# Pairwise bilinear field interactions, layer normalisation and a three-layer tower

A Trainium2 kernel in raw Bass, and a series of changes to it. Each change is traced through the code, then its result is given.

The kernel handles 2048 samples in 8 chunks of 256, with 40 fields packed into 10 blocks of four. For each block the tensor engine brings the embeddings into `turn_ps`, by one-hot look-up for blocks 0 and 1 and by transposing gathered rows for the rest; the scalar engine splits them into high and low parts, and the sync engine sends the parts through `x_spill` into `x_a`. Each chunk then runs 55 groups: the tensor engine forms tiles from `w_a` and `x_a`, the vector engine multiplies them by `xt`, and the tensor engine sums the products into `h_ps`. The normalisation and tower of one chunk run inside the next chunk's groups (the last chunk's run after its own groups), and the first three blocks of the next chunk are prepared near the end of the current one. Counting semaphores alone order the engines and the transfers.

## The inputs

The reference program's inputs, by name, type and shape:

~~~text
dense_ctx: float32 [2048, 16]
ids: int32 [2048, 40]
tbl_0: float32 [125000, 32]
tbl_1: float32 [12500, 32]
tbl_2: float32 [1250, 32]
tbl_3: float32 [125000, 32]
tbl_4: float32 [125000, 32]
tbl_5: float32 [1000, 32]
tbl_6: float32 [125000, 32]
tbl_7: float32 [1250, 32]
tbl_8: float32 [1250, 32]
tbl_9: float32 [12500, 32]
tbl_10: float32 [1000, 32]
tbl_11: float32 [1000, 32]
tbl_12: float32 [12500, 32]
tbl_13: float32 [125000, 32]
tbl_14: float32 [1000, 32]
tbl_15: float32 [1250, 32]
tbl_16: float32 [1250, 32]
tbl_17: float32 [125000, 32]
tbl_18: float32 [125000, 32]
tbl_19: float32 [1250, 32]
tbl_20: float32 [1000, 32]
tbl_21: float32 [1000, 32]
tbl_22: float32 [12500, 32]
tbl_23: float32 [1000, 32]
tbl_24: float32 [1250, 32]
tbl_25: float32 [12500, 32]
tbl_26: float32 [12500, 32]
tbl_27: float32 [1250, 32]
tbl_28: float32 [12500, 32]
tbl_29: float32 [1000, 32]
tbl_30: float32 [1000, 32]
tbl_31: float32 [1000, 32]
tbl_32: float32 [1000, 32]
tbl_33: float32 [1250, 32]
tbl_34: float32 [1000, 32]
tbl_35: float32 [1000, 32]
tbl_36: float32 [1000, 32]
tbl_37: float32 [1000, 32]
tbl_38: float32 [1000, 32]
tbl_39: float32 [1000, 32]
W_top1: float32 [32, 512]
b_top1: float32 [512]
W_top2: float32 [512, 256]
b_top2: float32 [256]
W_top3: float32 [256, 1]
L0_rec_W: float32 [780, 32, 32]
L0_rec_dense_w: float32 [780, 16]
L0_rec_dense_b: float32 [16]
L0_rec_gamma: float32 [16]
L0_rec_beta: float32 [16]
~~~

## The kernel

This version passes the check below.

~~~python
from contextlib import ExitStack
import concourse.bass as bass
from concourse import mybir
F32 = mybir.dt.float32
F32R = mybir.dt.float32r
F16 = mybir.dt.float16
BF16 = mybir.dt.bfloat16
I32 = mybir.dt.int32
ALU = mybir.AluOpType
ACT = mybir.ActivationFunctionType
AX_X = mybir.AxisListType.X
P = 128
BATCH = 2048
FIELDS = 40
E = 32
D = 16
CH = 256
NCH = BATCH // CH
BT = CH // P
R = P // E
NC = FIELDS // R
H1, H2 = 512, 256
K1 = H1 // P
K2 = H2 // P
LN_EPS = 1e-3
GROUPS = [(c, a, R if a < c else R - 1) for c in range(NC) for a in range(c + 1)]
NG = len(GROUPS)
TILE0 = [sum(n for _, _, n in GROUPS[:g]) for g in range(NG + 1)]
NT = TILE0[-1]
STEP_START = [c * (c + 1) // 2 for c in range(NC + 1)]
LOOKED = 2
SMALL = (5, 10, 11, 14, 20, 21, 23, 29)
ORDER = SMALL + tuple(f for f in range(FIELDS) if f not in SMALL)
TABLE = 1000
KT = 8
KP = TABLE // KT
HT = KT // 2
FETCHED = NC - LOOKED
T_SLOTS = 3
Q_SLOTS = 3
XT_SLOT = [0, 1, 2, 3, 0, 1, 2, 0, 1, 3]
XT_SLOTS = max(XT_SLOT) + 1
ROW_SLOTS = 4
LAG = 2
W_PIECES = [(0, 3), (3, 5), (5, 6), (6, 7), (7, 8), (8, 9), (9, 10)]
W_TILES = [(TILE0[STEP_START[c0]], TILE0[STEP_START[c1]]) for c0, c1 in W_PIECES]
LOOK_AT = {33 + t: (0, t) for t in range(KT)} | {42 + t: (1, t) for t in range(KT)}
MASK_AT = {g - 1: at for g, at in LOOK_AT.items()}
TURN_AT = {40: 0, 49: 1, 51: 2, 0: 3, 3: 4, 9: 5, 15: 6, 21: 7, 28: 8, 31: 9}
HIGH_AT = {g + 1: c for g, c in TURN_AT.items()}
AHEAD = 3
TOWER_AT = {5: "sum", 17: "turn", 18: 0, 19: 1, 20: 2, 23: 3, 24: "wide0", 26: "wide1", 27: "last"}
NORM_AT = 7
def build(nc, ids, small_ids, iota_in, ctx_in, W_in, dw_in, w1_in, w2_in, w3_in, b2_in, rows_in, ident_in, sel_in, *rest):
    tables, out = rest[:FIELDS], rest[FIELDS]
    with ExitStack() as ctx:
        def sb(name, shape, dt):
            return ctx.enter_context(nc.sbuf_tensor(name, shape, dt))
        def sem(name):
            return ctx.enter_context(nc.semaphore(name))
        w_a = sb("w_a", [P, NT * P], F32R)
        x_a = sb("x_a", [P, NC, R, CH], F32R)
        dw = sb("dw", [P, NT, D], F32)
        q_buf = sb("q_buf", [P, Q_SLOTS, R, CH], F32)
        xt = sb("xt", [P, XT_SLOTS, CH], F32)
        rows = sb("rows", [P, ROW_SLOTS, BT, P], F32)
        parts = sb("parts", [P, 2, 2, CH], F32R)
        ids_all = sb("ids_all", [P, NCH, FETCHED * R * BT], I32)
        look_w = sb("look_w", [P, KT, 3, P], BF16)
        iota = sb("iota", [P, KT], F32)
        ident = sb("ident", [P, P], F32)
        neg_ident = sb("neg_ident", [P, P], F32R)
        sel = sb("sel", [P, D], F32)
        w1 = sb("w1", [E + 1, H1], F32)
        w2 = sb("w2", [P, K1, H2], F32)
        w3 = sb("w3", [P, K2], F32)
        b2 = sb("b2", [P, K2], F32)
        row_consts = sb("row_consts", [P, 3, D], F32)
        h_sb = sb("h_sb", [P, BT, D], F32)
        sq = sb("sq", [P, BT, D], F32)
        stat = sb("stat", [P, 3, BT], F32)
        zc = sb("zc", [P, BT, P], F32)
        zct = sb("zct", [E + 1, CH], F32)
        hid1 = sb("hid1", [P, K1, CH], F32)
        hid2 = sb("hid2", [P, K2, CH], F32)
        h_parts = hid2[:, 0, :]
        y_sb = zct[0:1, :]
        masks = hid1[:, :, :].rearrange("p k b -> p (k b)").bitcast(BF16).rearrange("p (s c) -> p s c", s=2)
        ids16 = hid2[:, :, :].rearrange("p k b -> p (k b)").bitcast(F16)
        raw_tables = [x[:, :, :].rearrange("p k b -> p (k b)") for x in (hid1, w2)]
        raw_ids = xt[0:NCH * LOOKED * R, 0, :].bitcast(I32)
        part_ids = xt[0:NCH * LOOKED * R, 1, 0:CH // 2].bitcast(F16)
        w_raw = q_buf[:, :, :, :].rearrange("p g r b -> p (g r b)").rearrange("p (s c) -> p s c", s=2)
        w_stage = w_a[:, NT * P // 2:].rearrange("p (s c) -> p s c", s=2)
        t_ps = ctx.enter_context(nc.psum_tensor("t_ps", [P, T_SLOTS, R, CH], F32))
        side_ps = ctx.enter_context(nc.psum_tensor("side_ps", [P, 2, CH], F32))
        h_ps = ctx.enter_context(nc.psum_tensor("h_ps", [P, CH], F32))
        turn_ps = side_ps[:, 0, :]
        tower_ps = side_ps[:, 1, :]
        w_parts = [nc.dram_tensor(f"w_parts{n}", [2, P, (t1 - t0) * E], F32, kind="Internal").ap()
                   for n, (t0, t1) in enumerate(W_TILES)]
        tables_split = nc.dram_tensor("tables_split", [LOOKED, KP, KT * 3 * P], BF16, kind="Internal").ap()
        ids_small = nc.dram_tensor("ids_small", [NCH * LOOKED, R * CH], F16, kind="Internal").ap()
        x_spill = nc.dram_tensor("x_spill", [2, 2, E, R, CH], F32, kind="Internal").ap()
        ids_in = sem("ids_in")
        consts_in = sem("consts_in")
        ident_loaded, dw_loaded = sem("ident_loaded"), sem("dw_loaded")
        raw_in = [sem(f"raw_in{n}") for n in range(len(W_PIECES))]
        w_high_ready, w_split = sem("w_high_ready"), sem("w_split")
        w_written = [sem(f"w_written{n}") for n in range(len(W_PIECES))]
        w_in = [sem(f"w_in{n}") for n in range(len(W_PIECES))]
        neg_made, zc_filled, h_cleared = sem("neg_made"), sem("zc_filled"), sem("h_cleared")
        tables_in = [sem(f"tables_in{n}") for n in range(LOOKED)]
        tables_high, tables_rest, tables_mid = sem("tables_high"), sem("tables_rest"), sem("tables_mid")
        tables_low = sem("tables_low")
        tables_out = [sem(f"tables_out{n}") for n in range(LOOKED)]
        iota_loaded, small_in, small_ready, small_out = (sem("iota_loaded"), sem("small_in"), sem("small_ready"),
                                                         sem("small_out"))
        ids16_loaded, mask_ready, looked_up = sem("ids16_loaded"), sem("mask_ready"), sem("looked_up")
        half_loaded = [sem(f"half_loaded{n}") for n in range(2)]
        gathered = [sem(f"gathered{n}") for n in range(ROW_SLOTS)]
        turned, xt_ready, high_ready = sem("turned"), sem("xt_ready"), sem("high_ready")
        less_high, parts_ready = sem("less_high"), sem("parts_ready")
        spilled = [sem(f"spilled{n}") for n in range(2)]
        x_stacked = [sem(f"x_stacked{n}") for n in range(2)]
        t_ready, multiplied, summed = sem("t_ready"), sem("multiplied"), sem("summed")
        h_taken, sum_ready = sem("h_taken"), sem("sum_ready")
        ln_step, var_ready, dev_ready, z_ready = sem("ln_step"), sem("var_ready"), sem("dev_ready"), sem("z_ready")
        ctx_loaded, z_turned, zct_ready = sem("ctx_loaded"), sem("z_turned"), sem("zct_ready")
        lay1, act1, lay2, act2, lay3 = sem("lay1"), sem("act1"), sem("lay2"), sem("act2"), sem("lay3")
        y_taken, y_stored = sem("y_taken"), sem("y_stored")
        block = ctx.enter_context(nc.Block())
        NORM_STEPS = 8
        PER_SLOT = FETCHED // ROW_SLOTS * R * BT * 16
        def by_part(c):
            return raw_tables[c][0:KP, :].rearrange("p (r t e) -> p r t e", r=R, t=KT)
        def split_tables(s):
            return look_w[0:KP, :, s, :].rearrange("p t (r e) -> p r t e", r=R)
        @block.sync
        def _(sp):
            def load_ctx(k):
                sp.dma_start(zc[:, :, D:2 * D], ctx_in[k]).then_inc(ctx_loaded, 16)
            def store_y(k):
                sp.wait_ge(y_taken, k + 1)
                sp.dma_start(out[k * CH:(k + 1) * CH, :].rearrange("b o -> o b"), y_sb).then_inc(y_stored, 16)
            def send_block(k, c):
                m, n = c % 2, k * NC + c
                sp.wait_ge(parts_ready, n + 1)
                if n >= 2:
                    sp.wait_ge(x_stacked[m], 32 * (n // 2))
                for r in range(R):
                    sp.dma_start(x_spill[m, :, :, r, :].rearrange("s e b -> e s b"),
                                 parts[E * r:E * r + E, m, :, :].bitcast(F32)).then_inc(spilled[m], 16)
            def stack_block(k, c):
                m, n = c % 2, k * NC + c
                sp.wait_ge(spilled[m], R * 16 * (n // 2 + 1))
                if k:
                    last_use = STEP_START[NC - 1] + c
                    sp.wait_ge(multiplied, (k - 1) * NG + last_use + 1)
                for half in range(2):
                    sp.dma_start(x_a[64 * half:64 * half + 64, c, :, :].bitcast(F32),
                                 x_spill[m].rearrange("s e r b -> (s e) r b")).then_inc(x_stacked[m], 16)
            def load_ids16(k, c):
                n = k * LOOKED + c
                if n:
                    sp.wait_ge(mask_ready, n * KT)
                if k > 1:
                    sp.wait_ge(lay3, k - 1)
                sp.dma_start(ids16, ids_small[n:n + 1, :].to_broadcast([P, R * CH])).then_inc(ids16_loaded, 16)
            def load_half(k, c, h):
                n = k * LOOKED + c
                if n:
                    sp.wait_ge(looked_up, (n - 1) * KT + HT * (h + 1))
                sp.dma_start(look_w[0:KP, HT * h:HT * h + HT, :, :],
                             tables_split[c, :, HT * 3 * P * h:HT * 3 * P * (h + 1)]
                             .rearrange("p (t s c) -> p t s c", t=HT, s=3)).then_inc(half_loaded[h], 16)
            sp.dma_start(ids_all[:, :, :], ids).then_inc(ids_in, 16)
            sp.dma_start(raw_ids, small_ids).then_inc(small_in, 16)
            for c in reversed(range(LOOKED)):
                for r in range(R):
                    sp.dma_start(raw_tables[c][0:KP, r * KT * E:(r + 1) * KT * E],
                                 tables[ORDER[R * c + r]].rearrange("(p t) e -> p (t e)", t=KT))\
                      .then_inc(tables_in[c], 16)
            sp.dma_start(iota[:, :], iota_in).then_inc(iota_loaded, 16)
            sp.dma_start(ident[:, :], ident_in).then_inc(ident_loaded, 16)
            sp.wait_ge(small_ready, 1)
            sp.dma_start(ids_small.rearrange("n (r b) -> (n r) b", r=R), part_ids).then_inc(small_out, 16)
            for n in range(len(W_PIECES) + 1):
                if n < len(W_PIECES):
                    if n >= 2:
                        sp.wait_ge(w_split, n - 1)
                    t0, t1 = W_TILES[n]
                    sp.dma_start(w_raw[:, n % 2, 0:(t1 - t0) * E], W_in[:, t0 * E:t1 * E]).then_inc(raw_in[n], 16)
                if n == 1:
                    for m, c in enumerate(reversed(range(LOOKED))):
                        sp.wait_ge(tables_low, m + 1)
                        sp.dma_start(tables_split[c], look_w[0:KP, :, :, :].rearrange("p t s c -> p (t s c)"))\
                          .then_inc(tables_out[c], 16)
                if n >= 1:
                    t0, t1 = W_TILES[n - 1]
                    sp.wait_ge(w_split, n)
                    sp.dma_start(w_parts[n - 1].rearrange("s p c -> p s c"),
                                 w_stage[:, :, t0 * E:t1 * E].bitcast(F32)).then_inc(w_written[n - 1], 16)
                if n == 3:
                    sp.wait_ge(small_out, 16)
                    load_ids16(0, 0)
                    sp.wait_ge(tables_out[0], 16)
                    sp.wait_ge(tables_out[1], 16)
                    load_half(0, 0, 0)
                    load_half(0, 0, 1)
                if n == 4:
                    sp.dma_start(dw[:, :, :], dw_in).then_inc(dw_loaded, 16)
            def load_w(n):
                t0, t1 = W_TILES[n]
                sp.wait_ge(w_written[n], 16)
                if t1 > NT // 2:
                    for m in range(n, len(W_PIECES)):
                        sp.wait_ge(w_written[m], 16)
                for g in range(R):
                    sp.dma_start(w_a[E * g:E * g + E, t0 * P:t1 * P].bitcast(F32),
                                 w_parts[n][g // 2].rearrange("(e q) c -> e (q c)", q=P // E)).then_inc(w_in[n], 16)
            load_w(0)
            load_half(0, 1, 0)
            load_ids16(0, 1)
            load_half(0, 1, 1)
            for n in range(AHEAD):
                send_block(0, n)
                if n + 1 < AHEAD:
                    load_w(n + 1)
                stack_block(0, n)
            for dst, src in ((sel, sel_in), (w1, w1_in), (w3, w3_in), (b2, b2_in)):
                sp.dma_start(dst[:, :], src).then_inc(consts_in, 16)
            for dst, src in ((w2, w2_in), (row_consts, rows_in)):
                sp.dma_start(dst[:, :, :], src).then_inc(consts_in, 16)
            load_ctx(0)
            W_LOAD_AT = {3: [3], 4: [4], 6: [5], 7: [6]}
            for k in range(NCH):
                for c in range(NC):
                    if c == 8 and k + 1 < NCH:
                        load_ids16(k + 1, 0)
                    if c == 8 and k:
                        store_y(k - 1)
                    if k == 0 and c in W_LOAD_AT:
                        for n in W_LOAD_AT[c]:
                            load_w(n)
                    if c >= AHEAD:
                        send_block(k, c)
                        stack_block(k, c)
                    if c == 5 and k + 1 < NCH:
                        load_half(k + 1, 0, 0)
                        load_half(k + 1, 0, 1)
                if k:
                    sp.wait_ge(y_stored, 16 * k)
                    load_ctx(k)
                if k + 1 < NCH:
                    load_half(k + 1, 1, 0)
                    load_ids16(k + 1, 1)
                    load_half(k + 1, 1, 1)
                    send_block(k + 1, 0)
                    stack_block(k + 1, 0)
                    send_block(k + 1, 1)
                    send_block(k + 1, 2)
                    stack_block(k + 1, 1)
                    stack_block(k + 1, 2)
            store_y(NCH - 1)
            sp.wait_ge(y_stored, 16 * NCH)
        @block.gpsimd
        def _(pool):
            pool.wait_ge(ids_in, 16)
            for k in range(NCH):
                for j in range(FETCHED):
                    n = k * FETCHED + j
                    if n >= ROW_SLOTS:
                        pool.wait_ge(turned, n - ROW_SLOTS + 1)
                    for r in range(R):
                        for t in range(BT):
                            i = (R * j + r) * BT + t
                            pool.indirect_dma_start(
                                rows[:, j % ROW_SLOTS, t, E * r:E * r + E], None, tables[ORDER[R * (j + LOOKED) + r]],
                                bass.IndirectOffsetOnAxis(ids_all[:, k, i:i + 1], 0))\
                                .then_inc(gathered[j % ROW_SLOTS], 16)
            for m in range(ROW_SLOTS):
                pool.wait_ge(gathered[m], NCH * PER_SLOT)
        @block.scalar
        def _(act):
            copy = ACT.Copy
            def first_parts(k, c, first):
                if c < LOOKED:
                    act.wait_ge(looked_up, (k * LOOKED + c + 1) * KT)
                else:
                    act.wait_ge(turned, k * FETCHED + c - LOOKED + 1)
                before = [x for x in range(c) if XT_SLOT[x] == XT_SLOT[c]]
                if before:
                    act.wait_ge(multiplied, k * NG + STEP_START[before[-1] + 1])
                elif not first:
                    step = max(x for x in range(NC) if XT_SLOT[x] == XT_SLOT[c])
                    act.wait_ge(multiplied, k * NG - NG + STEP_START[step + 1])
                nc.scalar.activation(xt[:, XT_SLOT[c], :], turn_ps, copy).then_inc(xt_ready, 1)
                if not first or c >= 2:
                    act.wait_ge(spilled[c % 2], k * (NC // 2 * R * 16) + R * 16 * (c // 2))
                nc.scalar.activation(parts[:, c % 2, 0, :], turn_ps, copy).then_inc(high_ready, 1)
            def low_part(k, c):
                act.wait_ge(less_high, k * NC + c + 1)
                nc.scalar.activation(parts[:, c % 2, 1, :], turn_ps, copy).then_inc(parts_ready, 1)
            def split_w(n):
                t0, t1 = W_TILES[n]
                act.wait_ge(raw_in[n], 16)
                nc.scalar.activation(w_stage[:, 0, t0 * E:t1 * E], w_raw[:, n % 2, 0:(t1 - t0) * E], copy)\
                  .then_inc(w_high_ready, 1)
            def take_h(k):
                act.wait_ge(summed, k * NG + NG)
                nc.scalar.activation(h_parts, h_ps[:, :], copy).then_inc(h_taken, 1)
            def tower(k, piece):
                if piece == "turn":
                    act.wait_ge(z_turned, k + 1)
                    act.wait_ge(ctx_loaded, k * 16 + 16)
                    nc.scalar.activation(zct[:, :], tower_ps[0:E + 1, :], copy).then_inc(zct_ready, 1)
                elif piece == "last":
                    act.wait_ge(lay3, k + 1)
                    nc.scalar.activation(y_sb, tower_ps[0:1, :], copy).then_inc(y_taken, 1)
                elif piece in ("wide0", "wide1"):
                    n = int(piece[-1])
                    act.wait_ge(lay2, k * K2 + n + 1)
                    nc.scalar.activation(hid2[:, n, :], tower_ps, ACT.Relu, bias=b2[:, n:n + 1]).then_inc(act2, 1)
                elif piece != "sum":
                    act.wait_ge(lay1, k * K1 + piece + 1)
                    nc.scalar.activation(hid1[:, piece, :], tower_ps, ACT.Relu).then_inc(act1, 1)
            def root(k):
                act.wait_ge(var_ready, k + 1)
                nc.scalar.activation(stat[:, 1, :], stat[:, 1, :], ACT.Sqrt).then_inc(dev_ready, 1)
            def chunk(k, first, last):
                for g in range(NG):
                    if g == LAG - 1 and not first:
                        take_h(k - 1)
                    if g in HIGH_AT and (HIGH_AT[g] >= AHEAD or not last):
                        c = HIGH_AT[g]
                        low_part(k if c >= AHEAD else k + 1, c)
                    if g in TOWER_AT and not first:
                        tower(k - 1, TOWER_AT[g])
                    if g == NORM_AT + 7 and not first:
                        root(k - 1)
                    if g in TURN_AT and (TURN_AT[g] >= AHEAD or not last):
                        c = TURN_AT[g]
                        first_parts(k if c >= AHEAD else k + 1, c, first and c >= AHEAD)
            act.wait_ge(ident_loaded, 16)
            nc.scalar.activation(neg_ident[:, :], ident[:, :], copy, scale=-1.0).then_inc(neg_made, 1)
            act.wait_ge(small_in, 16)
            nc.scalar.activation(part_ids, raw_ids, copy).then_inc(small_ready, 1)
            for n, c in enumerate(reversed(range(LOOKED))):
                act.wait_ge(tables_in[c], R * 16)
                if n:
                    act.wait_ge(tables_out[c + 1], 16)
                nc.scalar.activation(split_tables(0), by_part(c), copy).then_inc(tables_high, 1)
                act.wait_ge(tables_rest, n + 1)
                nc.scalar.activation(split_tables(1), by_part(c), copy).then_inc(tables_mid, 1)
            for n in range(len(W_PIECES)):
                split_w(n)
            for c in range(AHEAD):
                first_parts(0, c, True)
                low_part(0, c)
            act.wait_ge(consts_in, 16 * 6)
            chunk(0, True, False)
            with act.Fori(1, NCH - 1) as k:
                chunk(k, False, False)
            chunk(NCH - 1, False, True)
            take_h(NCH - 1)
            root(NCH - 1)
            for piece in TOWER_AT.values():
                tower(NCH - 1, piece)
        @block.vector
        def _(dve):
            def split_w(n):
                t0, t1 = W_TILES[n]
                dve.wait_ge(w_high_ready, n + 1)
                nc.vector.tensor_tensor(w_stage[:, 1, t0 * E:t1 * E], w_raw[:, n % 2, 0:(t1 - t0) * E],
                                        w_stage[:, 0, t0 * E:t1 * E].bitcast(F32), ALU.subtract)\
                  .then_inc(w_split, 1)
            def multiply(k, g, first):
                c, _, n = GROUPS[g]
                if g == STEP_START[c]:
                    dve.wait_ge(xt_ready, k * NC + c + 1)
                if g >= Q_SLOTS:
                    dve.wait_ge(summed, k * NG + g - Q_SLOTS + 1)
                elif not first:
                    before = max(x for x in range(NG) if x % Q_SLOTS == g)
                    dve.wait_ge(summed, k * NG - NG + before + 1)
                dve.wait_ge(t_ready, k * NG + g + 1)
                x = xt[:, XT_SLOT[c], :].unsqueeze(1).to_broadcast([P, n, CH])
                nc.vector.tensor_tensor(q_buf[:, g % Q_SLOTS, 0:n, :], t_ps[:, g % T_SLOTS, 0:n, :], x,
                                        ALU.mult).then_inc(multiplied, 1)
            def wide(ap):
                return ap.unsqueeze(2).to_broadcast([P, BT, D])
            def const(n):
                return row_consts[:, n, :].unsqueeze(1).to_broadcast([P, BT, D])
            def norm(k, n):
                def after(count):
                    dve.wait_ge(ln_step, k * NORM_STEPS + count)
                v = nc.vector
                total, var, inv = stat[:, 0, :], stat[:, 1, :], stat[:, 2, :]
                if n == 0:
                    dve.wait_ge(sum_ready, k + 1)
                    h = tower_ps[:, 0:BT * D].rearrange("p (t d) -> p t d", t=BT)
                    v.tensor_tensor(h_sb[:, :, :], h, const(0), ALU.add).then_inc(ln_step, 1)
                elif n == 1:
                    after(1)
                    v.tensor_reduce(total, h_sb[:, :, :], AX_X, ALU.add).then_inc(ln_step, 1)
                elif n == 2:
                    after(2)
                    v.tensor_scalar(total, total, 1.0 / D, None, ALU.mult).then_inc(ln_step, 1)
                elif n == 3:
                    after(3)
                    v.tensor_tensor(h_sb[:, :, :], h_sb[:, :, :], wide(total), ALU.subtract).then_inc(ln_step, 1)
                elif n == 4:
                    after(4)
                    v.tensor_tensor(sq[:, :, :], h_sb[:, :, :], h_sb[:, :, :], ALU.mult).then_inc(ln_step, 1)
                elif n == 5:
                    after(5)
                    v.tensor_reduce(var, sq[:, :, :], AX_X, ALU.add).then_inc(ln_step, 1)
                elif n == 6:
                    after(6)
                    v.tensor_scalar(var, var, 1.0 / D, LN_EPS, ALU.mult, ALU.add).then_inc(var_ready, 1)
                elif n == 7:
                    v.tensor_tensor(sq[:, :, :], h_sb[:, :, :], const(1), ALU.mult).then_inc(ln_step, 1)
                    dve.wait_ge(dev_ready, k + 1)
                    v.reciprocal(inv, var).then_inc(ln_step, 1)
                elif n == 8:
                    after(NORM_STEPS)
                    v.tensor_tensor(h_sb[:, :, :], sq[:, :, :], wide(inv), ALU.mult).then_inc(z_ready, 1)
                elif n == 9:
                    dve.wait_ge(z_ready, 2 * k + 1)
                    v.tensor_tensor(zc[:, :, 0:D], h_sb[:, :, :], const(2), ALU.add).then_inc(z_ready, 1)
            def make_mask(k, c, t):
                n = (k * LOOKED + c) * KT + t
                if t == 0:
                    dve.wait_ge(ids16_loaded, (k * LOOKED + c) * 16 + 16)
                if not isinstance(n, int) or n >= 2:
                    dve.wait_ge(looked_up, n - 1)
                nc.vector.tensor_scalar(masks[0:KP, t % 2, :], ids16[0:KP, :], iota[0:KP, t:t + 1], None,
                                        ALU.is_equal).then_inc(mask_ready, 1)
            def chunk(k, first, last):
                for g in range(NG):
                    multiply(k, g, first)
                    if NORM_AT <= g < NORM_AT + 10 and not first:
                        norm(k - 1, g - NORM_AT)
                    if g in MASK_AT and not last:
                        make_mask(k + 1, *MASK_AT[g])
            nc.vector.memset(h_ps[:, :], 0.0).then_inc(h_cleared, 1)
            nc.vector.memset(zc[:, :, E:E + 1], 1.0).then_inc(zc_filled, 1)
            nc.vector.memset(zc[:, :, E + 1:P], 0.0).then_inc(zc_filled, 1)
            for n, c in enumerate(reversed(range(LOOKED))):
                dve.wait_ge(tables_high, n + 1)
                nc.vector.tensor_tensor(by_part(c), by_part(c), split_tables(0), ALU.subtract).then_inc(tables_rest, 1)
                dve.wait_ge(tables_mid, n + 1)
                nc.vector.tensor_tensor(split_tables(2), by_part(c), split_tables(1), ALU.subtract)\
                  .then_inc(tables_low, 1)
            for n in range(len(W_PIECES)):
                split_w(n)
            dve.wait_ge(iota_loaded, 16)
            for c in range(LOOKED):
                for t in range(KT):
                    make_mask(0, c, t)
            dve.wait_ge(consts_in, 16 * 6)
            chunk(0, True, False)
            with dve.Fori(1, NCH - 1) as k:
                chunk(k, False, False)
            chunk(NCH - 1, False, True)
            for n in range(10):
                norm(NCH - 1, n)
        @block.tensor
        def _(pe):
            mm = nc.tensor.matmul
            def turn(k, c, first):
                j = c - LOOKED
                pe.wait_ge(gathered[j % ROW_SLOTS], k * PER_SLOT + (j // ROW_SLOTS + 1) * R * BT * 16)
                if not first or c >= 1:
                    pe.wait_ge(parts_ready, k * NC + c)
                for t in range(BT):
                    last = mm(turn_ps[:, P * t:P * t + P], rows[:, j % ROW_SLOTS, t, :], ident[:, :],
                              is_transpose=True, start=(t == 0), stop=False, skip_group_check=True)
                last.then_inc(turned, 1)
            def look_up(k, c, t, first):
                if t == 0 and not (first and c == 0):
                    pe.wait_ge(parts_ready, k * NC + c)
                if t % HT == 0:
                    pe.wait_ge(half_loaded[t // HT], (k * LOOKED + c) * 16 + 16)
                pe.wait_ge(mask_ready, (k * LOOKED + c) * KT + t + 1)
                for s in range(3):
                    for r in range(R):
                        last = mm(turn_ps[E * r:E * r + E, :], look_w[0:KP, t, s, E * r:E * r + E],
                                  masks[0:KP, t % 2, CH * r:CH * r + CH], start=(t == 0 and s == 0), stop=False,
                                  skip_group_check=True)
                last.then_inc(looked_up, 1)
            def take_high(k, c):
                pe.wait_ge(xt_ready, k * NC + c + 1)
                pe.wait_ge(high_ready, k * NC + c + 1)
                mm(turn_ps, neg_ident[:, :], parts[:, c % 2, 0, :], start=False, stop=True,
                   skip_group_check=True).then_inc(less_high, 1)
            def make_tiles(k, g, first):
                c, a, n = GROUPS[g]
                if g >= T_SLOTS:
                    pe.wait_ge(multiplied, k * NG + g - T_SLOTS + 1)
                elif not first:
                    before = max(x for x in range(NG) if x % T_SLOTS == g)
                    pe.wait_ge(multiplied, k * NG - NG + before + 1)
                if first and a == 0:
                    for piece, (c0, _) in enumerate(W_PIECES):
                        if c0 == c:
                            pe.wait_ge(w_in[piece], R * 16)
                if a == c:
                    pe.wait_ge(x_stacked[c % 2], k * (NC // 2 * 32) + 32 * (c // 2 + 1))
                for r in range(n):
                    tile = TILE0[g] + r
                    last = mm(t_ps[:, g % T_SLOTS, r, :], w_a[:, tile * P:tile * P + P], x_a[:, a, r, :],
                              start=True, stop=True)
                last.then_inc(t_ready, 1)
            def sum_products(k, g):
                pe.wait_ge(multiplied, k * NG + g + 1)
                for r in range(GROUPS[g][2]):
                    last = mm(h_ps[E * r:E * r + D, :], dw[:, TILE0[g] + r, :], q_buf[:, g % Q_SLOTS, r, :],
                              start=(g == 0 or (g == 1 and r == R - 1)), stop=(g >= NG - 2),
                              skip_group_check=True)
                last.then_inc(summed, 1)
            def tower(k, piece):
                if piece == "sum":
                    for t in range(BT):
                        last = mm(tower_ps[:, D * t:D * t + D], h_parts[:, P * t:P * t + P], sel[:, :],
                                  start=(t == 0), stop=(t == BT - 1), skip_group_check=True)
                    last.then_inc(sum_ready, 1)
                elif piece == "turn":
                    pe.wait_ge(z_ready, 2 * k + 2)
                    pe.wait_ge(ctx_loaded, k * 16 + 16)
                    for t in range(BT):
                        last = mm(tower_ps[:, P * t:P * t + P], zc[:, t, :], ident[:, :], is_transpose=True,
                                  start=(t == 0), stop=(t == BT - 1), skip_group_check=True)
                    last.then_inc(z_turned, 1)
                elif piece in ("wide0", "wide1"):
                    n = int(piece[-1])
                    if n == 0:
                        pe.wait_ge(act1, k * K1 + K1)
                    else:
                        pe.wait_ge(act2, k * K2 + n)
                    for m in range(K1):
                        last = mm(tower_ps, w2[:, m, P * n:P * n + P], hid1[:, m, :], start=(m == 0),
                                  stop=(m == K1 - 1))
                    last.then_inc(lay2, 1)
                elif piece == "last":
                    pe.wait_ge(act2, k * K2 + K2)
                    for m in range(K2):
                        last = mm(tower_ps[0:1, :], w3[:, m:m + 1], hid2[:, m, :], start=(m == 0), stop=(m == K2 - 1))
                    last.then_inc(lay3, 1)
                else:
                    if piece == 0:
                        pe.wait_ge(zct_ready, k + 1)
                    else:
                        pe.wait_ge(act1, k * K1 + piece)
                    mm(tower_ps, w1[:, P * piece:P * piece + P], zct[:, :], start=True, stop=True).then_inc(lay1, 1)
            def tower_read(k, piece):
                if piece == "sum":
                    pe.wait_ge(ln_step, k * NORM_STEPS + 1)
                elif piece == "turn":
                    pe.wait_ge(zct_ready, k + 1)
                elif piece in ("wide0", "wide1"):
                    pe.wait_ge(act2, k * K2 + int(piece[-1]) + 1)
                elif piece == "last":
                    pe.wait_ge(y_taken, k + 1)
                else:
                    pe.wait_ge(act1, k * K1 + piece + 1)
            def chunk(k, first, last):
                for g in range(NG):
                    make_tiles(k, g, first)
                    if g >= LAG:
                        if g == LAG and first:
                            pe.wait_ge(dw_loaded, 16)
                            pe.wait_ge(consts_in, 16 * 6)
                        if g == LAG and not first:
                            pe.wait_ge(h_taken, k)
                        sum_products(k, g - LAG)
                    elif not first:
                        sum_products(k - 1, NG - LAG + g)
                    if g in HIGH_AT and (HIGH_AT[g] >= AHEAD or not last):
                        c = HIGH_AT[g]
                        take_high(k if c >= AHEAD else k + 1, c)
                    if g in TOWER_AT and not first:
                        turns = [x for x in HIGH_AT if x <= g and HIGH_AT[x] >= AHEAD]
                        pe.wait_ge(parts_ready, k * NC + (HIGH_AT[max(turns)] + 1))
                        tower(k - 1, TOWER_AT[g])
                    if g in TURN_AT and (TURN_AT[g] >= AHEAD or not last):
                        c = TURN_AT[g]
                        pieces = [x for x in TOWER_AT if x <= g]
                        if pieces and not first:
                            tower_read(k - 1, TOWER_AT[max(pieces)])
                        if c >= LOOKED:
                            turn(k if c >= AHEAD else k + 1, c, False)
                    if g in LOOK_AT and not last:
                        look_up(k + 1, *LOOK_AT[g], False)
            pe.wait_ge(ident_loaded, 16)
            pe.wait_ge(neg_made, 1)
            pe.wait_ge(zc_filled, 2)
            pe.wait_ge(h_cleared, 1)
            for c in range(AHEAD):
                if c < LOOKED:
                    for t in range(KT):
                        look_up(0, c, t, True)
                else:
                    turn(0, c, False)
                take_high(0, c)
            chunk(0, True, False)
            with pe.Fori(1, NCH - 1) as k:
                chunk(k, False, False)
            chunk(NCH - 1, False, True)
            for g in range(NG - LAG, NG):
                sum_products(NCH - 1, g)
            pe.wait_ge(h_taken, NCH)
            for piece in TOWER_AT.values():
                tower(NCH - 1, piece)
def kernel(**inputs):
    import numpy as np
    import concourse.bacc as bacc
    from concourse import mybir as mb
    from concourse.bass_utils import run_bass_kernel_spmd as run
    a = {n: np.ascontiguousarray(v) for n, v in inputs.items()}
    ids = a["ids"][:, ORDER[LOOKED * R:]].reshape(NCH, BT, P, FETCHED * R).transpose(2, 0, 3, 1)
    W, dense_w = a["L0_rec_W"], a["L0_rec_dense_w"]
    w_tiles = np.zeros((E, NT, R, E), W.dtype)
    dw_tiles = np.zeros((R, E, NT, D), dense_w.dtype)
    pair = 0
    place = {f: n for n, f in enumerate(ORDER)}
    for f in range(FIELDS):
        for g in range(f + 1, FIELDS):
            i, j = sorted((place[f], place[g]))
            tile = TILE0[STEP_START[j // R] + i // R] + i % R
            w_tiles[:, tile, j % R, :] = W[pair] if ORDER[i] == f else W[pair].T
            dw_tiles[j % R, :, tile, :] = dense_w[pair]
            pair += 1
    sel = np.zeros((P, D), np.float32)
    for g in range(R):
        sel[E * g:E * g + D] = np.eye(D, dtype=np.float32)
    rows = np.stack([a["L0_rec_dense_b"], a["L0_rec_gamma"], a["L0_rec_beta"]])
    arrays = {
        "ids": ids.reshape(P, NCH, FETCHED * R * BT),
        "small_ids": a["ids"][:, SMALL].reshape(NCH, CH, LOOKED * R).transpose(0, 2, 1).reshape(-1, CH),
        "iota": np.arange(P * KT, dtype=np.float32).reshape(P, KT),
        "dense_ctx": a["dense_ctx"].reshape(NCH, BT, P, D).transpose(0, 2, 1, 3),
        "W": np.concatenate([w_tiles[:, t0:t1].reshape(P, (t1 - t0) * E) for t0, t1 in W_TILES], axis=1),
        "dense_w": dw_tiles.reshape(P, NT, D),
        "w1": np.concatenate([a["W_top1"], a["b_top1"][None]]),
        "w2": a["W_top2"].reshape(K1, P, H2).transpose(1, 0, 2),
        "w3": a["W_top3"].reshape(K2, P).T,
        "b2": a["b_top2"].reshape(K2, P).T,
        "rows": np.broadcast_to(rows[None], (P, 3, D)),
        "ident": np.eye(P, dtype=np.float32),
        "sel": sel,
    }
    for f in range(FIELDS):
        arrays[f"tbl_{f}"] = a[f"tbl_{f}"]
    arrays = {f"in_{n}": np.ascontiguousarray(v) for n, v in arrays.items()}
    nc = bacc.Bacc("TRN2", target_bir_lowering=False, num_devices=1)
    args = [nc.dram_tensor(n, v.shape, mb.dt.from_np(v.dtype), kind="ExternalInput").ap() for n, v in arrays.items()]
    out = nc.dram_tensor("out_y", (BATCH, 1), F32, kind="ExternalOutput").ap()
    build(nc, *args, out)
    r = run(nc, [arrays], core_ids=[0])
    return r.results[0]["out_y"]
~~~

## The check

Each version is built for the chip and then run in the instruction-level simulator with its race detector on. The run must end, and the outputs must be finite and agree with the reference within bounds. A version can fail by a data race (a PSUM bank conflict among them), a semaphore race, a deadlock, NaN or inf, wrong values, a read of memory that it has not written, or a refusal by the build. The simulator fills memory that was never written with NaN and refuses most reads of bytes that still belong to an earlier tile.

## Change 1, to the kernel above

~~~diff
--- before.py
+++ after.py
@@ -121,7 +121,7 @@
         gathered = [sem(f"gathered{n}") for n in range(ROW_SLOTS)]
         turned, xt_ready, high_ready = sem("turned"), sem("xt_ready"), sem("high_ready")
         less_high, parts_ready = sem("less_high"), sem("parts_ready")
-        spilled = [sem(f"spilled{n}") for n in range(2)]
+        spilled = sem("spilled")
         x_stacked = [sem(f"x_stacked{n}") for n in range(2)]
         t_ready, multiplied, summed = sem("t_ready"), sem("multiplied"), sem("summed")
         h_taken, sum_ready = sem("h_taken"), sem("sum_ready")
@@ -150,10 +150,10 @@
                     sp.wait_ge(x_stacked[m], 32 * (n // 2))
                 for r in range(R):
                     sp.dma_start(x_spill[m, :, :, r, :].rearrange("s e b -> e s b"),
-                                 parts[E * r:E * r + E, m, :, :].bitcast(F32)).then_inc(spilled[m], 16)
+                                 parts[E * r:E * r + E, m, :, :].bitcast(F32)).then_inc(spilled, 16)
             def stack_block(k, c):
                 m, n = c % 2, k * NC + c
-                sp.wait_ge(spilled[m], R * 16 * (n // 2 + 1))
+                sp.wait_ge(spilled, R * 16 * (n + 1))
                 if k:
                     last_use = STEP_START[NC - 1] + c
                     sp.wait_ge(multiplied, (k - 1) * NG + last_use + 1)
@@ -297,7 +297,7 @@
                     act.wait_ge(multiplied, k * NG - NG + STEP_START[step + 1])
                 nc.scalar.activation(xt[:, XT_SLOT[c], :], turn_ps, copy).then_inc(xt_ready, 1)
                 if not first or c >= 2:
-                    act.wait_ge(spilled[c % 2], k * (NC // 2 * R * 16) + R * 16 * (c // 2))
+                    act.wait_ge(spilled, k * (NC * R * 16) + R * 16 * (c - 1))
                 nc.scalar.activation(parts[:, c % 2, 0, :], turn_ps, copy).then_inc(high_ready, 1)
             def low_part(k, c):
                 act.wait_ge(less_high, k * NC + c + 1)
~~~

The change replaces the two `spilled` semaphores, one per parity of the block, with a single one, and rescales the counts that `stack_block` and `first_parts` wait for. Two things are to be checked: whether the count in `stack_block(k + 1, 1)` proves that block's own `x_spill` writes have landed, and whether the count in `first_parts` proves the earlier reads of `parts[:, c % 2]` have finished.

After the blocks of chunk 0 the sync engine runs `send_block` and `stack_block` for (1, 0), then `send_block(k + 1, 1)`, `send_block(k + 1, 2)` and `stack_block(k + 1, 1)`. Each send adds 64 to `spilled`: 704 through (1, 0), 768 with (1, 1), 832 with (1, 2). `stack_block(1, 1)` has n = 11 and waits for 768, with both blocks' transfers already issued. The Trainium skill's page "DMA: Bandwidth & Descriptors" says that when two transfers in flight share a semaphore, early completions of the later one can fill the earlier one's count. The wait can pass with part of (1, 1) missing from `x_spill[1]`, which is then copied into `x_a`.

`first_parts` waits for 64 * (n - 1), meaning blocks through n - 2. That is exact wherever block n - 1 is sent after `stack_block` of n - 2. At `first_parts(1, 3)` the count is again 768 over the same two blocks, a second fault. It is met later: the scalar engine gets there in chunk 1, behind `turned` at 10, whereas the sync engine's wait directly follows the four issues of (1, 2).

Verdict: it fails with a semaphore race.

Result: the version failed with a semaphore race.

~~~text
SemaphoreRace: SP (I-280) waits for semaphore $156 spilled >= 768, which can be met by SP (I-269) (incremented it to 720), SP (I-270) (incremented it to 736), SP (I-271) (incremented it to 752), SP (I-272) (incremented it to 768) and also by SP (I-275) (incremented it to 784), SP (I-276) (incremented it to 800), SP (I-277) (incremented it to 816), SP (I-278) (incremented it to 832): on hardware the wait may pass after either.
~~~

## Change 2, to the kernel above

This one passes the check and is taken as given; later changes start from it.

~~~diff
--- before.py
+++ after.py
@@ -44,9 +44,9 @@
 LAG = 2
 W_PIECES = [(0, 3), (3, 5), (5, 6), (6, 7), (7, 8), (8, 9), (9, 10)]
 W_TILES = [(TILE0[STEP_START[c0]], TILE0[STEP_START[c1]]) for c0, c1 in W_PIECES]
-LOOK_AT = {33 + t: (0, t) for t in range(KT)} | {42 + t: (1, t) for t in range(KT)}
+LOOK_AT = {35 + t: (0, t) for t in range(KT)} | {45 + t: (1, t) for t in range(KT)}
 MASK_AT = {g - 1: at for g, at in LOOK_AT.items()}
-TURN_AT = {40: 0, 49: 1, 51: 2, 0: 3, 3: 4, 9: 5, 15: 6, 21: 7, 28: 8, 31: 9}
+TURN_AT = {42: 0, 52: 1, 53: 2, 1: 3, 4: 4, 9: 5, 15: 6, 21: 7, 28: 8, 31: 9}
 HIGH_AT = {g + 1: c for g, c in TURN_AT.items()}
 AHEAD = 3
 TOWER_AT = {5: "sum", 17: "turn", 18: 0, 19: 1, 20: 2, 23: 3, 24: "wide0", 26: "wide1", 27: "last"}
@@ -121,7 +121,7 @@
         gathered = [sem(f"gathered{n}") for n in range(ROW_SLOTS)]
         turned, xt_ready, high_ready = sem("turned"), sem("xt_ready"), sem("high_ready")
         less_high, parts_ready = sem("less_high"), sem("parts_ready")
-        spilled = [sem(f"spilled{n}") for n in range(2)]
+        spilled = sem("spilled")
         x_stacked = [sem(f"x_stacked{n}") for n in range(2)]
         t_ready, multiplied, summed = sem("t_ready"), sem("multiplied"), sem("summed")
         h_taken, sum_ready = sem("h_taken"), sem("sum_ready")
@@ -143,17 +143,15 @@
             def store_y(k):
                 sp.wait_ge(y_taken, k + 1)
                 sp.dma_start(out[k * CH:(k + 1) * CH, :].rearrange("b o -> o b"), y_sb).then_inc(y_stored, 16)
-            def send_block(k, c):
+            def stack_block(k, c):
                 m, n = c % 2, k * NC + c
                 sp.wait_ge(parts_ready, n + 1)
                 if n >= 2:
                     sp.wait_ge(x_stacked[m], 32 * (n // 2))
                 for r in range(R):
                     sp.dma_start(x_spill[m, :, :, r, :].rearrange("s e b -> e s b"),
-                                 parts[E * r:E * r + E, m, :, :].bitcast(F32)).then_inc(spilled[m], 16)
-            def stack_block(k, c):
-                m, n = c % 2, k * NC + c
-                sp.wait_ge(spilled[m], R * 16 * (n // 2 + 1))
+                                 parts[E * r:E * r + E, m, :, :].bitcast(F32)).then_inc(spilled, 16)
+                sp.wait_ge(spilled, R * 16 * (n + 1))
                 if k:
                     last_use = STEP_START[NC - 1] + c
                     sp.wait_ge(multiplied, (k - 1) * NG + last_use + 1)
@@ -224,10 +222,9 @@
             load_ids16(0, 1)
             load_half(0, 1, 1)
             for n in range(AHEAD):
-                send_block(0, n)
+                stack_block(0, n)
                 if n + 1 < AHEAD:
                     load_w(n + 1)
-                stack_block(0, n)
             for dst, src in ((sel, sel_in), (w1, w1_in), (w3, w3_in), (b2, b2_in)):
                 sp.dma_start(dst[:, :], src).then_inc(consts_in, 16)
             for dst, src in ((w2, w2_in), (row_consts, rows_in)):
@@ -244,9 +241,8 @@
                         for n in W_LOAD_AT[c]:
                             load_w(n)
                     if c >= AHEAD:
-                        send_block(k, c)
                         stack_block(k, c)
-                    if c == 5 and k + 1 < NCH:
+                    if c == AHEAD and k + 1 < NCH:
                         load_half(k + 1, 0, 0)
                         load_half(k + 1, 0, 1)
                 if k:
@@ -256,12 +252,8 @@
                     load_half(k + 1, 1, 0)
                     load_ids16(k + 1, 1)
                     load_half(k + 1, 1, 1)
-                    send_block(k + 1, 0)
-                    stack_block(k + 1, 0)
-                    send_block(k + 1, 1)
-                    send_block(k + 1, 2)
-                    stack_block(k + 1, 1)
-                    stack_block(k + 1, 2)
+                    for c in range(AHEAD):
+                        stack_block(k + 1, c)
             store_y(NCH - 1)
             sp.wait_ge(y_stored, 16 * NCH)
         @block.gpsimd
@@ -297,7 +289,7 @@
                     act.wait_ge(multiplied, k * NG - NG + STEP_START[step + 1])
                 nc.scalar.activation(xt[:, XT_SLOT[c], :], turn_ps, copy).then_inc(xt_ready, 1)
                 if not first or c >= 2:
-                    act.wait_ge(spilled[c % 2], k * (NC // 2 * R * 16) + R * 16 * (c // 2))
+                    act.wait_ge(spilled, k * (NC * R * 16) + R * 16 * (c - 1))
                 nc.scalar.activation(parts[:, c % 2, 0, :], turn_ps, copy).then_inc(high_ready, 1)
             def low_part(k, c):
                 act.wait_ge(less_high, k * NC + c + 1)
~~~

## Change 3, on top of change 2

~~~diff
--- before.py
+++ after.py
@@ -563,7 +563,6 @@
                     if g >= LAG:
                         if g == LAG and first:
                             pe.wait_ge(dw_loaded, 16)
-                            pe.wait_ge(consts_in, 16 * 6)
                         if g == LAG and not first:
                             pe.wait_ge(h_taken, k)
                         sum_products(k, g - LAG)
@@ -597,6 +596,7 @@
                     turn(0, c, False)
                 take_high(0, c)
             chunk(0, True, False)
+            pe.wait_ge(consts_in, 16 * 6)
             with pe.Fori(1, NCH - 1) as k:
                 chunk(k, False, False)
             chunk(NCH - 1, False, True)
@@ -633,7 +633,8 @@
         "small_ids": a["ids"][:, SMALL].reshape(NCH, CH, LOOKED * R).transpose(0, 2, 1).reshape(-1, CH),
         "iota": np.arange(P * KT, dtype=np.float32).reshape(P, KT),
         "dense_ctx": a["dense_ctx"].reshape(NCH, BT, P, D).transpose(0, 2, 1, 3),
-        "W": np.concatenate([w_tiles[:, t0:t1].reshape(P, (t1 - t0) * E) for t0, t1 in W_TILES], axis=1),
+        "W": np.concatenate([w_tiles[:, t0:t1].reshape(E, P // E, (t1 - t0) * E).transpose(1, 0, 2)
+                             .reshape(P, (t1 - t0) * E) for t0, t1 in W_TILES], axis=1),
         "dense_w": dw_tiles.reshape(P, NT, D),
         "w1": np.concatenate([a["W_top1"], a["b_top1"][None]]),
         "w2": a["W_top2"].reshape(K1, P, H2).transpose(1, 0, 2),
~~~

The change moves the tensor engine's `consts_in` wait from the first chunk to just before its `Fori` loop, and reorders the rows of the host array `W` so that the quarter index precedes `e`. Two things are to be checked: whether no matmul in `chunk(0, True, False)` reads a constant counted by `consts_in`, and whether the row order of `W` matches the `(e q)` grouping in `load_w`.

The loads counted by `consts_in` fill `sel`, `w1`, `w3`, `b2`, `w2` and `row_consts`. On the tensor engine only `tower` reads any of them, and in `chunk` that call stands under `if g in TOWER_AT and not first`. The matmuls of `chunk(0, True, False)` read `w_a`, `x_a`, `dw`, `q_buf`, `rows`, `look_w`, `masks`, `parts` and the identities. The moved wait still precedes the first `tower`, at g = 5 of chunk 1, so this place holds.

For W, `w_tiles[:, t0:t1]` has e as its outer axis, and each e is cut into P // E = 4 quarters. After `.transpose(1, 0, 2)` host row p holds quarter p // 32 of e = p % 32. The rows pass unchanged through `w_raw`, `w_stage` and `w_parts`. `load_w` then reads `"(e q) c -> e (q c)"`, taking row 4e + q as quarter q of e.

The two orders agree only where 4e + q = 32q + e, that is 3e = 31q: rows 0 and 127. Partition E * g + 1 takes rows 4 to 7, quarter 0 of e = 4 to 7. The other 126 rows put finite weights under wrong indices, and every product in `t_ps` is built from them.

Verdict: it gives wrong values.

Result: the version gave wrong values.

~~~text
output 0 (2048, 1): relative error 1.689e-01 (under 2e-2 is asked for); farthest at (1936, 0): -0.30362921953201294 for -0.04080086946487427
~~~

## Change 4, on top of change 2

~~~diff
--- before.py
+++ after.py
@@ -473,8 +473,10 @@
             def look_up(k, c, t, first):
                 if t == 0 and not (first and c == 0):
                     pe.wait_ge(parts_ready, k * NC + c)
-                if t % HT == 0:
-                    pe.wait_ge(half_loaded[t // HT], (k * LOOKED + c) * 16 + 16)
+                if first and c == 0:
+                    pe.wait_ge(tables_low, LOOKED)
+                elif t % HT == 0:
+                    pe.wait_ge(half_loaded[t // HT], (k * LOOKED + c) * 16)
                 pe.wait_ge(mask_ready, (k * LOOKED + c) * KT + t + 1)
                 for s in range(3):
                     for r in range(R):
@@ -563,7 +565,6 @@
                     if g >= LAG:
                         if g == LAG and first:
                             pe.wait_ge(dw_loaded, 16)
-                            pe.wait_ge(consts_in, 16 * 6)
                         if g == LAG and not first:
                             pe.wait_ge(h_taken, k)
                         sum_products(k, g - LAG)
@@ -597,6 +598,7 @@
                     turn(0, c, False)
                 take_high(0, c)
             chunk(0, True, False)
+            pe.wait_ge(consts_in, 16 * 6)
             with pe.Fori(1, NCH - 1) as k:
                 chunk(k, False, False)
             chunk(NCH - 1, False, True)
~~~

The change makes the first `look_up` wait on `tables_low`, lowers the other `half_loaded` thresholds by 16, and moves the tensor engine's `consts_in` wait to before its `Fori` loop. Two things are to be checked: whether `half_loaded` at the new threshold proves that the table being looked up has landed, and whether `look_w` holds table group 0 and is not written during the first `look_up`.

For table group n = k * LOOKED + c, `load_half` brings `half_loaded[h]` to 16n + 16, while the new wait asks for 16n. In the prologue `look_up(0, 1, 0, True)` takes the `elif` branch and waits for `half_loaded[0]` at 16. `load_half(0, 0, 0)` brings 16 and `load_half(0, 1, 0)` brings 32; the second is released at `looked_up` 4, halfway through the first group's look-ups, so it can be in flight here. Either increment satisfies the wait. After the first alone, the matmuls read group 0's rows, or a half-overwritten `look_w`, for group 1's fields.

The table loop runs `reversed(range(LOOKED))`, so `tables_low` at 2 means all three parts of group 0 are in `look_w`. Yet `load_half(0, 0, 0)` and `load_half(0, 0, 1)` still write that buffer, and the first `look_up` no longer waits on `half_loaded`. `tables_split[0]` was stored from `look_w` itself, so the rewrite carries identical bytes. The wait at group 1 is the first that can let wrong rows through.

Verdict: it fails with a semaphore race.

Result: the version failed with a semaphore race.

~~~text
SemaphoreRace: PE (I-4155) waits for semaphore $145 half_loaded0 >= 16, which can be met by SP (I-86) (incremented it to 16) and also by SP (I-109) (incremented it to 32): on hardware the wait may pass after either.
~~~
